# Rework of the PSUM bank plan for the second half's raw attention scores and for the expert gating, with the pacing of the per-expert weight spreads

A Trainium2 kernel in raw Bass, reviewed for correctness before it was run.

## The reference

~~~python
import numpy as np
import jax
import jax.numpy as jnp
def _softmax(x, axis=-1):
    return jax.nn.softmax(x, axis=axis)
def _gelu(x):
    return jax.nn.gelu(x, approximate=True)
def _silu(x):
    return jax.nn.silu(x)
def _sigmoid(x):
    return jax.nn.sigmoid(x)
def _layernorm(x, axis=-1, eps=1e-05):
    m = jnp.mean(x, axis=axis, keepdims=True)
    v = jnp.var(x, axis=axis, keepdims=True)
    return (x - m) / jnp.sqrt(v + eps)
def _scatter_add(tgt, idx, src, axis=0):
    return tgt.at[idx].add(src)
def _segment_sum(src, seg, n):
    return jax.ops.segment_sum(src, seg, n)
kernel_name = 'mk_conv_attn_hybrid_d2_conv_nchw512_r4_4c7895'
def setup_inputs(seed: int=0):
    np.random.seed(seed)
    _w = jnp.asarray
    def _rec_inputs():
        import jax
        import jax.numpy as jnp
        _gk = jax.random.key(seed)
        x = 7.22e-05 + 1 * jax.random.normal(jax.random.fold_in(_gk, 1), (4, 128, 16, 16), jnp.float32)
        return x
    x = _rec_inputs()
    def _L0_conv_setup():
        import jax, jax.numpy as jnp
        import numpy as np
        B, C, H, W = (4, 128, 16, 16)
        C8 = C // 8
        key = jax.random.key(seed)
        ks = jax.random.split(key, 8)
        s = 0.02
        return {'x': jax.random.normal(ks[0], (B, C, H, W), dtype=jnp.float32), 'wq': jax.random.normal(ks[1], (C8, C), dtype=jnp.float32) * s, 'bq': jax.random.normal(ks[2], (C8,), dtype=jnp.float32) * s, 'wk': jax.random.normal(ks[3], (C8, C), dtype=jnp.float32) * s, 'bk': jax.random.normal(ks[4], (C8,), dtype=jnp.float32) * s, 'wv': jax.random.normal(ks[5], (C, C), dtype=jnp.float32) * s, 'bv': jax.random.normal(ks[6], (C,), dtype=jnp.float32) * s, 'gamma': jax.random.normal(ks[7], (1,), dtype=jnp.float32)}
    _L0_conv_all = _L0_conv_setup()
    _L0_conv_in = {k: v for k, v in _L0_conv_all.items() if k in ('wq', 'bq', 'wk', 'bk', 'wv', 'bv', 'gamma')}
    del _L0_conv_all
    def _L1_attn_setup():
        import jax, jax.numpy as jnp
        import numpy as np
        NHEAD = 8
        key = jax.random.key(seed)
        k1, k2, k3, k4 = jax.random.split(key, 4)
        B, N, I, KQ, V = (2, 1024, 128, 128, 128)
        x = jax.random.normal(k1, (B, N, I), dtype=jnp.float32)
        Wk = jax.random.normal(k2, (I, KQ), dtype=jnp.float32) * (1.0 / np.sqrt(I))
        Wq = jax.random.normal(k3, (I, KQ), dtype=jnp.float32) * (1.0 / np.sqrt(I))
        Wv = jax.random.normal(k4, (I, V), dtype=jnp.float32) * (1.0 / np.sqrt(I))
        return {'x': x, 'Wk': Wk, 'Wq': Wq, 'Wv': Wv}
    _L1_attn_all = _L1_attn_setup()
    _L1_attn_in = {k: v for k, v in _L1_attn_all.items() if k in ('Wk', 'Wq', 'Wv')}
    del _L1_attn_all
    def _L1_ffn_setup():
        import jax, jax.numpy as jnp
        import numpy as np
        B, S, D = (8, 512, 128)
        E, K, H = (8, 2, 512)
        key = jax.random.key(seed)
        ks = jax.random.split(key, 6)
        scale = 0.02
        return {'x': jax.random.normal(ks[0], (B, S, D), dtype=jnp.float32), 'gate_w': jax.random.normal(ks[1], (E, D), dtype=jnp.float32) * scale, 'w1': jax.random.normal(ks[2], (E, H, D), dtype=jnp.float32) * scale, 'b1': jax.random.normal(ks[3], (E, H), dtype=jnp.float32) * scale, 'w2': jax.random.normal(ks[4], (E, D, H), dtype=jnp.float32) * scale, 'b2': jax.random.normal(ks[5], (E, D), dtype=jnp.float32) * scale}
    _L1_ffn_all = _L1_ffn_setup()
    _L1_ffn_in = {k: v for k, v in _L1_ffn_all.items() if k in ('gate_w', 'w1', 'b1', 'w2', 'b2')}
    del _L1_ffn_all
    return {'x': x, 'L0_conv_wq': _L0_conv_in['wq'], 'L0_conv_bq': _L0_conv_in['bq'], 'L0_conv_wk': _L0_conv_in['wk'], 'L0_conv_bk': _L0_conv_in['bk'], 'L0_conv_wv': _L0_conv_in['wv'], 'L0_conv_bv': _L0_conv_in['bv'], 'L0_conv_gamma': _L0_conv_in['gamma'], 'L1_attn_Wk': _L1_attn_in['Wk'], 'L1_attn_Wq': _L1_attn_in['Wq'], 'L1_attn_Wv': _L1_attn_in['Wv'], 'L1_ffn_gate_w': _L1_ffn_in['gate_w'], 'L1_ffn_w1': _L1_ffn_in['w1'], 'L1_ffn_b1': _L1_ffn_in['b1'], 'L1_ffn_w2': _L1_ffn_in['w2'], 'L1_ffn_b2': _L1_ffn_in['b2']}
def reference(x, L0_conv_wq, L0_conv_bq, L0_conv_wk, L0_conv_bk, L0_conv_wv, L0_conv_bv, L0_conv_gamma, L1_attn_Wk, L1_attn_Wq, L1_attn_Wv, L1_ffn_gate_w, L1_ffn_w1, L1_ffn_b1, L1_ffn_w2, L1_ffn_b2):
    import jax
    import jax.numpy as jnp
    def _L0_conv_ref(x, wq, bq, wk, bk, wv, bv, gamma):
        import jax, jax.numpy as jnp
        import numpy as np
        B, C, H, W = (4, 128, 16, 16)
        C8 = C // 8
        b, c, h, w = x.shape
        q = jnp.einsum('bchw,oc->bohw', x, wq) + bq[None, :, None, None]
        k = jnp.einsum('bchw,oc->bohw', x, wk) + bk[None, :, None, None]
        v = jnp.einsum('bchw,oc->bohw', x, wv) + bv[None, :, None, None]
        qf = q.reshape(b, c // 8, h * w)
        kf = k.reshape(b, c // 8, h * w)
        energy = jnp.einsum('bci,bcj->bij', qf, kf).reshape(b, h, w, h, w)
        attn = jax.nn.softmax(energy, axis=-1)
        out = jnp.einsum('bchk,bhwkv->bcwv', v, attn)
        return gamma * out + x
    def _L1_attn_ref(x, Wk, Wq, Wv):
        import jax, jax.numpy as jnp
        import numpy as np
        NHEAD = 8
        B, N, _ = x.shape
        H = NHEAD
        k = (x @ Wk).reshape(B, N, H, -1)
        q = (x @ Wq).reshape(B, N, H, -1)
        v = (x @ Wv).reshape(B, N, H, -1)
        dk = k.shape[-1]
        scores = jnp.einsum('bnhd,bmhd->bnmh', k, q) / jnp.sqrt(jnp.asarray(dk, x.dtype))
        attn = jax.nn.softmax(scores, axis=-2)
        out = jnp.einsum('bnmh,bmhd->bnhd', attn, v)
        return out.reshape(B, N, -1)
    def _L1_ffn_ref(x, gate_w, w1, b1, w2, b2):
        import jax, jax.numpy as jnp
        import numpy as np
        B, S, D = (8, 512, 128)
        E, K, H = (8, 2, 512)
        batch, seq, dim = x.shape
        x_flat = x.reshape(-1, dim)
        T = x_flat.shape[0]
        gate_logits = x_flat @ gate_w.T
        topk_vals, topk_idx = jax.lax.top_k(gate_logits, K)
        topk_w = jax.nn.softmax(topk_vals, axis=-1)
        comb = jnp.zeros((T, E), dtype=x_flat.dtype)
        comb = comb.at[jnp.arange(T)[:, None], topk_idx].add(topk_w)
        out = jnp.zeros_like(x_flat)
        for e in range(E):
            h = jax.nn.gelu(x_flat @ w1[e].T + b1[e], approximate=False)
            y = h @ w2[e].T + b2[e]
            out = out + comb[:, e:e + 1] * y
        return out.reshape(batch, seq, dim)
    def _gn(v, G=32, eps=1e-05):
        B_, C_, H_, W_ = v.shape
        g = v.reshape(B_, G, C_ // G, H_, W_)
        m = jnp.mean(g, axis=(2, 3, 4), keepdims=True)
        s = jnp.var(g, axis=(2, 3, 4), keepdims=True)
        return ((g - m) / jnp.sqrt(s + eps)).reshape(v.shape)
    def _ln_c(v, eps=1e-06):
        m = jnp.mean(v, axis=1, keepdims=True)
        s = jnp.var(v, axis=1, keepdims=True)
        return (v - m) / jnp.sqrt(s + eps)
    def _ln_t(v, eps=1e-05):
        m = jnp.mean(v, axis=-1, keepdims=True)
        s = jnp.var(v, axis=-1, keepdims=True)
        return (v - m) / jnp.sqrt(s + eps)
    def _to_tokens(v):
        B_, C_, H_, W_ = v.shape
        return v.reshape(B_, C_, H_ * W_).transpose(0, 2, 1)
    def _from_tokens(t, like):
        B_, C_, H_, W_ = like.shape
        return t.transpose(0, 2, 1).reshape(B_, C_, H_, W_)
    x = _L0_conv_ref(x, L0_conv_wq, L0_conv_bq, L0_conv_wk, L0_conv_bk, L0_conv_wv, L0_conv_bv, L0_conv_gamma)
    t = _to_tokens(x)
    t = t + _L1_attn_ref(_ln_t(t), L1_attn_Wk, L1_attn_Wq, L1_attn_Wv)
    t = t + _L1_ffn_ref(_ln_t(t), L1_ffn_gate_w, L1_ffn_w1, L1_ffn_b1, L1_ffn_w2, L1_ffn_b2)
    x = _from_tokens(t, x)
    return x
_drawn_inputs = setup_inputs
def setup_inputs(seed=0):
    import zlib
    import numpy as np
    out = dict(_drawn_inputs(seed))
    spreads = {}
    factors = {'L0_conv_wq': 8.0,
     'L0_conv_bq': 8.0,
     'L0_conv_wk': 8.0,
     'L0_conv_bk': 8.0,
     'L0_conv_wv': 2.861,
     'L1_ffn_b1': 8.0,
     'L1_ffn_b2': 3.92}
    for name, (base, spread) in spreads.items():
        noise = np.random.default_rng([zlib.crc32(name.encode()), seed]).standard_normal(out[name].shape)
        drawn = base * np.exp(spread * noise) if base else spread * noise
        out[name] = jnp.asarray(drawn.astype(out[name].dtype))
    for name, factor in factors.items():
        out[name] = (out[name] * factor).astype(out[name].dtype)
    return out
~~~

## The kernel before

This version passed the check below.

Parts that the change does not touch are left out, as marked.

~~~python
import numpy as np
import concourse.bass as bass
from concourse import mybir
from concourse.alu_op_type import AluOpType as ALU
from contextlib import ExitStack
B, C, H, W = 4, 128, 16, 16
TOK = H * W
T = B * TOK
HALF = T // 2
NHALF = T // HALF
C8 = C // 8
QK = 32 + C8
HEADS, DK = 8, 16
E, HID = 8, 512
MT = HID // 128
W2N = 2
J = W // W2N
KQ, K4 = 4, 4
TILES = HALF // 128
EPS = 1e-5
GR, HR = 4, 4
BIG = 1e38
RSQRT_MAGIC = float(0x5F3759DF - (1 << 22))
ID0, AVG0, ONE0, MASK0, RANK0, CONSTS = 0, 128, 256, 320, 323, 331
def hybrid_program(nc, x_in, x_kh_in_dram, convw, convb, bv, gamma, attw, gate, w12, b1, b2, consts, out):
    f32, f32r, i32 = mybir.dt.float32, mybir.dt.float32r, mybir.dt.int32
    ACT = mybir.ActivationFunctionType
    AX = mybir.AxisListType
    scratch = nc.dram_tensor("attn_scratch", (KQ, 128, K4 * J * W), f32, kind="Internal").ap()
    with ExitStack() as ctx:
        def sb(name, shape, dt=f32):
            return ctx.enter_context(nc.sbuf_tensor(name, shape, dt))
        def sem(name):
            return ctx.enter_context(nc.semaphore(name))
# ... lines 35 to 58 left out
        A = room[:, 0:2048].rearrange("p (k j v) -> p k j v", k=W, j=J)
        S = room[:, 2048:4096].rearrange("p (q j k v) -> p q j k v", q=KQ, j=J, k=K4)
        AT = room[:, 4096:6144].rearrange("p (t n) -> p t n", t=2)
# ... lines 62 to 89 left out
        G = sb("G", [128, GR, HALF])
        hh = [sb(f"hh{i}", [128, HALF], f32r) for i in range(HR)]
        hl = [sb(f"hl{i}", [128, HALF], f32r) for i in range(HR)]
        part = sb("part", [128, 2, HALF])
        PS = ctx.enter_context(nc.psum_tensor("PS", [128, 8, 512], f32))
        x_in_s = [sem(f"x_in{p}") for p in range(NHALF)]
        x_kh_in, bv_in = sem("x_kh_in"), sem("bv_in")
        convw_in, attw_in, cst_in, w_in = sem("convw_in"), sem("attw_in"), sem("cst_in"), [sem(f"w_in{s}") for s in range(2)]
# ... lines 98 to 110 left out
        v_done, v_ready, vzero = sem("v_done"), sem("v_ready"), sem("vzero")
        raw_done, max_ready, q1_ready = sem("raw_done"), sem("max_ready"), sem("q1_ready")
        nmT_done, nmT_ready = sem("nmT_done"), sem("nmT_ready")
        score_done, prob_ready, pv_done = sem("score_done"), sem("prob_ready"), sem("pv_done")
        rcp_ready, att_ready, t2_ready = sem("rcp_ready"), sem("att_ready"), sem("t2_ready")
        logits_done, x2h_ready, x2l_ready = sem("logits_done"), sem("x2h_ready"), sem("x2l_ready")
        gstep, gap_ready, gexp_ready, comb_ready = sem("gstep"), sem("gap_ready"), sem("gexp_ready"), sem("comb_ready")
        combT_done, combT_ready, bias_done, acc_ready = sem("combT_done"), sem("combT_ready"), sem("bias_done"), sem("acc_ready")
        combB_done, combB_ready = sem("combB_done"), sem("combB_ready")
        wlo1_ready, wlo2_ready, up_done, gelu_done = sem("wlo1_ready"), sem("wlo2_ready"), sem("up_done"), sem("gelu_done")
        hh_ready, hl_ready, down_done = sem("hh_ready"), sem("hl_ready"), sem("down_done")
        part_ready, acc_done, out_sent = sem("part_ready"), sem("acc_done"), sem("out_sent")
        block = ctx.enter_context(nc.Block())
        def cols(p):
            return slice(p * HALF, (p + 1) * HALF)
        RAW_SLOTS = [[(4, 5), (6, 7)], [(6,), (7,)]]
        SCORE_SLOTS = [[(0, 1), (2, 3)], [(4,), (5,), (6,)]]
        PV_BANK = [6, 7, 7, 7]
        SLOTS = [4 // len(RAW_SLOTS[p][0]) for p in range(NHALF)]
        def slots_before(p, n):
            return 4 * sum(SLOTS[:p]) + n * SLOTS[p]
        VISITS = NHALF * E
        LAG = 3
        FREE = 10
        WEIGH_LAG = 8
        MEAN_BANK = [0, 4, 4, 4]
        VAR_BANK = [1, 5, 5, 5]
        QK_BANK = [0, 1, 2, 3]
        V_BANK = [4, 6]
        U_BANK, Y_BANK = (0, 1), (2, 3)
        GATING = [0, 31]
        RAW_STEPS, SCORES, UNIT_STEPS, ATTEND_LAST, NORM = 12, 13, 3, 24, 27
        HH_BY_ACT = SCORES
        LAST_UNIT = 7
        def raw_slots(n):
            if n >= RAW_STEPS:
                return []
            per_step = TILES * SLOTS[1] / RAW_STEPS
            return [(TILES + r // SLOTS[1], r % SLOTS[1]) for r in range(int(n * per_step), int((n + 1) * per_step))]
        def scores_unit(n):
            u, rest = divmod(n - SCORES, UNIT_STEPS)
            return 4 + u if rest == 0 and 0 <= u < 4 else None
        def attend_unit(n):
            return LAST_UNIT if n == ATTEND_LAST else scores_unit(n - UNIT_STEPS) if n < ATTEND_LAST else None
        def spread_experts(g):
            return range(E)[4 * (g - 7):4 * (g - 6)] if g >= 7 else []
        @block.sync
        def _(sp):
            for p in range(NHALF):
                sp.dma_start(x_sb[:, cols(p)], x_in[:, cols(p)]).then_inc(x_in_s[p], 16)
            sp.dma_start(x_kh[:, :], x_kh_in_dram).then_inc(x_kh_in, 16)
            sp.dma_start(attw_sb[:, :], attw).then_inc(attw_in, 16)
            def visit_weights(k, s):
                e = k % E if isinstance(k, int) else k - E
                if not (isinstance(k, int) and k < 2):
                    sp.wait_ge(wlo2_ready, k - 1)
                sp.dma_start(raw[s][:, :], w12[bass.ds(e, 1), :, :].rearrange("a p n -> (a p) n")).then_inc(w_in[s], 16)
                if not (isinstance(k, int) and k < 2):
# ... lines 169 to 183 left out
            with sp.Fori(FREE // 2, VISITS // 2) as i:
                for s in range(2):
                    visit_weights(2 * i + s, s)
            for p in range(NHALF):
                sp.wait_ge(acc_done, E * (p + 1))
                sp.dma_start(out[:, cols(p)], t2[:, cols(p)]).then_inc(out_sent, 16)
            sp.wait_ge(out_sent, 16 * NHALF)
        @block.gpsimd
        def _(pool):
# ... lines 193 to 204 left out
            def accumulate(k, s, p):
                pool.wait_ge(part_ready, k + 1)
                if isinstance(k, int) and k % E == 0:
                    pool.wait_ge(acc_ready, p + 1)
                if not (isinstance(k, int) and k == 0):
                    pool.wait_ge(acc_done, k)
                nc.gpsimd.tensor_tensor(t2[:, cols(p)], t2[:, cols(p)], part[:, s, :], ALU.add).then_inc(acc_done, 1)
            for k in range(2):
                low_weights(k, k, 0)
# ... lines 214 to 232 left out
        def _(act):
# ... lines 234 to 238 left out
            act.dma_start(gate_sb[:, :], gate).then_inc(cst_in, 16)
            act.dma_start(b2_sb[:, :], b2).then_inc(cst_in, 16)
            act.wait_ge(convw_in, 32)
            for p in range(NHALF):
# ... lines 243 to 255 left out
            def norm_square(n):
                act.wait_ge(dev_ready, n + 1)
                nc.scalar.activation(sq[:, cols(n % 2)], dev[:, cols(n % 2)], ACT.Square).then_inc(sq_ready, 1)
            def high_weights(k, s, n):
                if n == 0:
                    act.wait_ge(w_in[s], 8 * (k - s) + 16)
                if not (isinstance(k, int) and k < 2):
                    act.wait_ge((up_done, down_done)[n], MT * (k - 1))
                nc.scalar.activation(wst[s][2 * n][:, :], raw[s][:, n * HID:(n + 1) * HID], ACT.Copy)\
                    .then_inc((whi1_ready, whi2_ready)[n], 1)
            def high_part(p, n):
                g = n % 2
                act.wait_ge(qkv_done, 4 * p + n + 1)
                if n < 2:
                    nc.scalar.activation(kh[g][:, cols(p)], PS[:, QK_BANK[n], :], ACT.Copy).then_inc(hi_ready, 1)
                else:
                    if p:
                        act.wait_ge(lo_ready, n + 1)
                    nc.scalar.activation(qh[g][:, :], PS[:, QK_BANK[n], :], ACT.Copy).then_inc(hi_ready, 1)
                    nc.scalar.activation(q1[g][:, cols(p)], PS[:, QK_BANK[n], :], ACT.Identity, scale=hi_mask,
                                         bias=row16).then_inc(q1_ready, 1)
            def exps(u, s):
                p = u // 4
                banks = SCORE_SLOTS[p][(SLOTS[p] * (u % 4) + s) % len(SCORE_SLOTS[p])]
                w = len(banks)
                act.wait_ge(score_done, slots_before(p, u % 4) + s + 1)
                if u >= 2:
                    act.wait_ge(pv_done, u - 1)
                nc.scalar.activation(probs[:, u % 2, w * s:w * s + w, :, :].rearrange("p a b c -> p (a b c)"),
                                     PS[:, banks[0]:banks[0] + w, :].rearrange("p a b -> p (a b)"), ACT.Exp,
                                     scale=DK ** -0.5).then_inc(prob_ready, 1)
            def gate_exp(p):
                act.wait_ge(gap_ready, p + 1)
                nc.scalar.activation(g_s[:, 4, :], g_s[:, 3, :], ACT.Exp).then_inc(gexp_ready, 1)
            def comb_copy(p, e):
                act.wait_ge(combB_done, p * E + e + 1)
                nc.scalar.activation(combB[:, p, e, :], PS[:, 4 + e % 2, :], ACT.Copy).then_inc(combB_ready, 1)
            def gelu(n, k, s):
                if s % MT == 0:
                    act.wait_ge(b1_in[s // MT], 8 * (k - s // MT) + 16)
                act.wait_ge(up_done, n + 1)
                if not (isinstance(n, int) and n < GR):
                    act.wait_ge(hl_ready, n - GR + 1)
                bias = b1c[s // MT][:, s % MT:s % MT + 1]
                if isinstance(n, int) and n < HH_BY_ACT:
                    if n >= HR:
                        act.wait_ge(down_done, n - HR + 1)
                    nc.scalar.activation(hh[s % HR][:, :], PS[:, U_BANK[s % 2], :], ACT.Gelu, bias=bias)\
                        .then_inc(hh_ready, 1)
                nc.scalar.activation(G[:, s % GR, :], PS[:, U_BANK[s % 2], :], ACT.Gelu, bias=bias)\
                    .then_inc(gelu_done, 1)
            for k in range(2):
# ... lines 308 to 313 left out
            for u in range(4):
                for s in range(SLOTS[0]):
                    exps(u, s)
                if u == 0:
# ... lines 318 to 354 left out
        def _(dve):
# ... lines 356 to 361 left out
            for i in range(2):
                dve.wait_ge(vT_done, i + 1)
                nc.vector.tensor_tensor(vT[:, 4 * i:4 * i + 4, :],
                                        PS[:, 4 + i, :].rearrange("p (a c) -> p a c", c=C),
                                        bv_sb[:, :].unsqueeze(1).broadcast_to([128, 4, C]), ALU.add).then_inc(vT_ready, 1)
            dve.wait_ge(energy_done, 1)
            En = PS[:, 0:4, :].rearrange("p a b -> p (a b)").rearrange("p (j k v) -> p j k v", j=J, k=W)
# ... lines 369 to 374 left out
            def sums(q):
                dve.wait_ge(exp_ready, q + 1)
                nc.vector.tensor_reduce(csum[:, q], A[:, q * K4:(q + 1) * K4, :, :].rearrange("p k j v -> p (k j) v"),
                                        AX.X, ALU.add).then_inc(csum_ready, 1)
                dve.wait_ge(csum_ready, q + 1)
                nc.vector.reciprocal(crcp[:, q], csum[:, q]).then_inc(crcp_ready, 1)
# ... lines 381 to 386 left out
            for p in range(NHALF):
# ... lines 388 to 391 left out
                nc.vector.scalar_tensor_tensor(
                    t1[:, cols(p)].rearrange("p (b n) -> p b n", b=2), PS[:, 4 + 2 * p:6 + 2 * p, 0:TOK],
                    gamma_sb[:, 0:1], x_sb[:, cols(p)].rearrange("p (b n) -> p b n", b=2),
                    ALU.mult, ALU.add).then_inc(t1_ready, 1)
            steps = [0]
            def then(ins):
                steps[0] += 1
                ins.then_inc(gstep, 1)
# ... lines 400 to 405 left out
            def norm_rstd(n):
                dve.wait_ge(var_done, n + 1)
                then(nc.vector.tensor_scalar(nv[:, :], PS[:, VAR_BANK[n], 0:TILES], 0.5, 0.5 * EPS, ALU.mult, ALU.add))
                then(nc.vector.tensor_scalar(ny[:, :].bitcast(i32), nv[:, :].bitcast(i32), -0.5, RSQRT_MAGIC,
                                             ALU.mult, ALU.add))
                for k in range(3):
                    then(nc.vector.tensor_tensor(na[:, :], ny[:, :], ny[:, :], ALU.mult))
                    then(nc.vector.scalar_tensor_tensor(na[:, :], na[:, :], -1.0, nv[:, :], ALU.mult, ALU.mult))
                    last = nc.vector.scalar_tensor_tensor(ny[:, :], na[:, :], 1.5, ny[:, :], ALU.add, ALU.mult)
                    if k < 2:
                        then(last)
                last.then_inc(rstd_ready, 1)
            def norm_out(n):
                dve.wait_ge(spread_done, n + 1)
                nc.vector.tensor_tensor(xn[:, cols(n % 2)], dev[:, cols(n % 2)], PS[:, VAR_BANK[n], :],
                                        ALU.mult).then_inc(xn_ready, 1)
            def low_part(p, n):
                g = n % 2
                dve.wait_ge(hi_ready, 4 * p + n + 1)
                if n < 2:
                    nc.vector.tensor_tensor(kl[g][:, cols(p)], PS[:, QK_BANK[n], :], kh[g][:, cols(p)].bitcast(f32),
                                            ALU.subtract).then_inc(lo_ready, 1)
                else:
                    dve.wait_ge(q1_ready, 2 * p + g + 1)
                    nc.vector.scalar_tensor_tensor(qs[g][:, cols(p)], qh[g][:, :].bitcast(f32), lo_mask,
                                                   PS[:, QK_BANK[n], :], ALU.mult, ALU.add).then_inc(lo_ready, 1)
            def values(p):
                dve.wait_ge(v_done, p + 1)
                dst = vpad[:, TILES * p:TILES * (p + 1), :, :].rearrange("p t h c -> p (t h c)")\
                    .rearrange("p (th r) -> p th r", r=64)
                src = PS[:, V_BANK[p], :].rearrange("p (th r) -> p th r", r=32)
                for par in range(2):
                    nc.vector.tensor_copy(dst[:, :, 48 * par:48 * par + DK], src[:, :, DK * par:DK * (par + 1)])\
                        .then_inc(v_ready, 1)
            def raw_max(t, s):
                p = t // TILES
                n = slots_before(p, t % TILES) + s
                banks = RAW_SLOTS[p][n % 2]
                w = len(banks)
                dve.wait_ge(raw_done, n + 1)
                cols16 = nmx[:, :, t, :].rearrange("p g (j c) -> p j g c", c=32)[:, w * s:w * s + w, :, DK]
                nc.vector.tensor_reduce(cols16, PS[:, banks[0]:banks[0] + w, :].rearrange("p b (g m) -> p b g m", g=2),
                                        AX.X, ALU.max, negate=True).then_inc(max_ready, 1)
            def max_rows(p):
                for g in range(2):
                    dve.wait_ge(nmT_done, 2 * p + g + 1)
                    nc.vector.tensor_tensor(kl[g][:, cols(p)], kl[g][:, cols(p)].bitcast(f32), PS[:, 4 + g, :],
                                            ALU.add).then_inc(nmT_ready, 1)
            def attend(b):
                tok = slice(b * TOK, (b + 1) * TOK)
# ... lines 456 to 459 left out
                dve.wait_ge(att_ready, b + 1)
                nc.vector.tensor_tensor(t2[:, tok], t1[:, tok], att[:, b % 2, :], ALU.add).then_inc(t2_ready, 1)
            def split_x2(p):
                dve.wait_ge(xn_ready, NHALF + p + 1)
                nc.vector.tensor_copy(x2h[:, cols(p)], xn[:, cols(p)]).then_inc(x2h_ready, 1)
                dve.wait_ge(x2h_ready, p + 1)
                nc.vector.tensor_tensor(x2l[:, cols(p)], xn[:, cols(p)], x2h[:, cols(p)].bitcast(f32), ALU.subtract)\
                    .then_inc(x2l_ready, 1)
            def spread(v):
                return v.unsqueeze(2).broadcast_to([128, TILES, E])
            def first_of(logits, top, onehot):
                then(nc.vector.tensor_reduce(top, logits, AX.X, ALU.max))
                then(nc.vector.tensor_tensor(g_eq[:, :, :], logits, spread(top), ALU.is_equal))
                then(nc.vector.tensor_tensor(g_key[:, :, :], g_eq[:, :, :],
                                             rank.unsqueeze(1).broadcast_to([128, TILES, E]), ALU.mult))
                then(nc.vector.tensor_reduce(g_s[:, 2, :], g_key[:, :, :], AX.X, ALU.max))
                then(nc.vector.tensor_tensor(onehot, g_key[:, :, :], spread(g_s[:, 2, :]), ALU.is_equal))
            def top_two(p, stage):
                if stage == 0:
                    dve.wait_ge(logits_done, p + 1)
                    then(nc.vector.tensor_copy(lg[:, :, :].rearrange("p t e -> p (t e)"), PS[:, 4, 0:TILES * E]))
                    first_of(lg[:, :, :], g_s[:, 0, :], g_oh1[:, :, :])
                elif stage == 1:
                    then(nc.vector.scalar_tensor_tensor(g_l2[:, :, :], g_oh1[:, :, :], -BIG, lg[:, :, :],
                                                        ALU.mult, ALU.add))
                    first_of(g_l2[:, :, :], g_s[:, 1, :], g_oh2[:, :, :])
                elif stage == 2:
                    nc.vector.tensor_tensor(g_s[:, 3, :], g_s[:, 1, :], g_s[:, 0, :], ALU.subtract)\
                        .then_inc(gap_ready, 1)
                else:
                    dve.wait_ge(gexp_ready, p + 1)
                    then(nc.vector.tensor_scalar(g_s[:, 5, :], g_s[:, 4, :], 1.0, None, ALU.add))
                    then(nc.vector.reciprocal(g_s[:, 6, :], g_s[:, 5, :]))
                    then(nc.vector.tensor_tensor(g_s[:, 7, :], g_s[:, 4, :], g_s[:, 6, :], ALU.mult))
                    then(nc.vector.tensor_tensor(g_oh1[:, :, :], g_oh1[:, :, :], spread(g_s[:, 6, :]), ALU.mult))
                    then(nc.vector.tensor_tensor(g_oh2[:, :, :], g_oh2[:, :, :], spread(g_s[:, 7, :]), ALU.mult))
                    nc.vector.tensor_tensor(comb[:, p], g_oh1[:, :, :], g_oh2[:, :, :], ALU.add)\
                        .then_inc(comb_ready, 1)
            def comb_rows(p):
                dve.wait_ge(combT_done, p + 1)
                nc.vector.tensor_copy(combT[:, cols(p)], PS[0:E, 5, :]).then_inc(combT_ready, 1)
            def bias_sum(p):
                dve.wait_ge(bias_done, p + 1)
                nc.vector.tensor_tensor(t2[:, cols(p)], t2[:, cols(p)], PS[:, 4, :], ALU.add).then_inc(acc_ready, 1)
            def parts(n, s):
                dve.wait_ge(gelu_done, n + 1)
                if not (isinstance(n, int) and n < HR):
                    dve.wait_ge(down_done, n - HR + 1)
                if not (isinstance(n, int) and n < HH_BY_ACT):
                    nc.vector.tensor_copy(hh[s % HR][:, :], G[:, s % GR, :]).then_inc(hh_ready, 1)
                dve.wait_ge(hh_ready, n + 1)
                nc.vector.tensor_tensor(hl[s % HR][:, :], G[:, s % GR, :], hh[s % HR][:, :].bitcast(f32), ALU.subtract)\
                    .then_inc(hl_ready, 1)
            def weigh(k, s):
                dve.wait_ge(down_done, MT * (k + 1))
                if isinstance(k, int):
                    if k < 2:
                        dve.wait_ge(combB_ready, k + 1)
                    else:
                        dve.wait_ge(acc_done, k - 1)
                        dve.wait_ge(combB_ready, k + 1)
                    weights = combB[:, k // E, k % E, :]
                else:
                    dve.wait_ge(acc_done, k - 1)
                    weights = combB[:, 1, bass.ds(k - E, 1), :].rearrange("p a t -> p (a t)")
                nc.vector.tensor_tensor(part[:, s, :], PS[:, Y_BANK[s], :], weights, ALU.mult).then_inc(part_ready, 1)
            norm_dev(0)
            norm_rstd(0)
# ... lines 528 to 532 left out
            for t in range(TILES):
                for s in range(SLOTS[0]):
                    raw_max(t, s)
            max_rows(0)
# ... lines 537 to 549 left out
            for n in range(MT * FREE):
# ... lines 551 to 553 left out
                if n >= WEIGH_LAG and n % MT == 0:
                    k = (n - WEIGH_LAG) // MT
                    weigh(k, k % 2)
                for p in range(NHALF):
                    g = n - GATING[p]
                    for stage, at in enumerate((0, 1, 2, 3)):
                        if g == at:
                            top_two(p, stage)
                    if g == 5:
                        comb_rows(p)
                    if g == 6:
                        bias_sum(p)
                if n == RAW_STEPS:
                    max_rows(1)
                if attend_unit(n - 1) in (5, 7):
                    attend(attend_unit(n - 1) // 2)
                if n == NORM:
                    norm_dev(3)
                if n == NORM + 1:
                    norm_rstd(3)
                if n == NORM + 2:
                    norm_out(3)
                    split_x2(1)
            with dve.Fori(FREE // 2, VISITS // 2) as i:
                for s in range(2 * MT):
# ... lines 579 to 581 left out
            for k in range(VISITS - WEIGH_LAG // MT, VISITS):
                weigh(k, k % 2)
        @block.tensor
        def _(pe):
            mm = nc.tensor.matmul
            pe.wait_ge(convw_in, 32)
            for p in range(NHALF):
                pe.wait_ge(x_in_s[p], 16)
                mm(PS[0:QK, p, :], convw_sb[:, 0:QK], x_sb[:, cols(p)], start=True, stop=True).then_inc(proj_done, 1)
            pe.wait_ge(x_kh_in, 16)
            for b in range(B):
                for kt in range(2):
                    i = 2 * b + kt
                    toks = x_kh[:, i * 128:(i + 1) * 128]
                    last = mm(PS[:, 4 + i // 4, (i % 4) * C:(i % 4 + 1) * C], toks, convw_sb[:, QK:QK + C],
                              start=True, stop=True)
                if b % 2:
                    last.then_inc(vT_done, 1)
            pe.wait_ge(cq_ready, B)
            pe.wait_ge(ck_ready, NHALF)
            for j in range(J):
                for b in range(B):
# ... lines 604 to 616 left out
            def norm_mean(n):
                p = n % 2
                pe.wait_ge((t1_ready, t2_ready)[n // 2], 2 * (p + 1) if n // 2 else p + 1)
                if n == 1:
                    pe.wait_ge(nmT_ready, 2)
                mm(PS[:, MEAN_BANK[n], :], avg, (t1, t2)[n // 2][:, cols(p)], start=True, stop=True)\
                    .then_inc(mean_done, 1)
            def norm_var(n):
                pe.wait_ge(sq_ready, n + 1)
                for t in range(TILES):
                    last = mm(PS[:, VAR_BANK[n], t:t + 1],
                              sq[:, n % 2 * HALF + t * 128:n % 2 * HALF + (t + 1) * 128], avg[:, 0:1],
                              start=True, stop=True)
                last.then_inc(var_done, 1)
            def norm_spread(n):
                pe.wait_ge(rstd_ready, n + 1)
                for t in range(TILES):
                    last = nc.tensor.transpose(PS[:, VAR_BANK[n], t * 128:(t + 1) * 128],
                                               ny[:, t:t + 1].broadcast_to([128, 128]), ident)
                last.then_inc(spread_done, 1)
            def project(p, n):
                if n == 0:
                    pe.wait_ge(xn_ready, p + 1)
                mm(PS[:, QK_BANK[n], :], attw_sb[:, n * 128:(n + 1) * 128], xn[:, cols(p)], start=True, stop=True)\
                    .then_inc(qkv_done, 1)
            def project_v(p):
                for t in range(TILES):
                    last = mm(PS[:, V_BANK[p], t * 128:(t + 1) * 128],
                              xn[:, p * HALF + t * 128:p * HALF + (t + 1) * 128],
                              attw_sb[:, 512:640], start=True, stop=True)
                last.then_inc(v_done, 1)
            def head_rows(j):
                return slice(32 * j, 32 * j + 32)
            def raw_scores(t, s):
                p, b = t // TILES, t // 2
                n = slots_before(p, t % TILES) + s
                if s == 0 and t % TILES == 0:
                    pe.wait_ge(lo_ready, 4 * (p + 1))
                    pe.wait_ge(v_ready, 2 * (p + 1))
                if n == 1:
                    pe.wait_ge(t1_ready, 2)
                if n % (4 * SLOTS[0]) >= 2 or n >= slots_before(1, 0) + 2:
                    pe.wait_ge(max_ready, n - 1)
                banks = RAW_SLOTS[p][n % 2]
                for a, bank in enumerate(banks):
                    j = len(banks) * s + a
                    for g in range(2):
                        last = mm(PS[:, bank, g * TOK:(g + 1) * TOK], kh[g][head_rows(j), t * 128:(t + 1) * 128],
                                  qs[g][head_rows(j), b * TOK:(b + 1) * TOK], start=True, stop=True)
                last.then_inc(raw_done, 1)
            def max_transpose(p):
                pe.wait_ge(max_ready, slots_before(p, 4))
                if p:
                    pe.wait_ge(combB_ready, E)
                for g in range(2):
                    for t in range(TILES):
                        last = nc.tensor.transpose(PS[:, 4 + g, t * 128:(t + 1) * 128], nmx[:, g, TILES * p + t, :],
                                                   ident)
                    last.then_inc(nmT_done, 1)
            def scores(u, s):
                b, g, p = u // 2, u % 2, u // 4
                pe.wait_ge(nmT_ready, 4 if p else g + 1)
                n = slots_before(p, u % 4) + s
                if n - len(SCORE_SLOTS[p]) >= slots_before(p, 0):
                    pe.wait_ge(prob_ready, n - len(SCORE_SLOTS[p]) + 1)
                tok = slice(b * TOK, (b + 1) * TOK)
                slots = SCORE_SLOTS[p]
                banks = slots[(SLOTS[p] * (u % 4) + s) % len(slots)]
                for a, bank in enumerate(banks):
                    rows = head_rows(len(banks) * s + a)
                    for mt in range(2):
                        o = PS[:, bank, mt * TOK:(mt + 1) * TOK]
                        m = slice(b * TOK + mt * 128, b * TOK + (mt + 1) * 128)
                        mm(o, qs[g][rows, m], kh[g][rows, tok], start=True, stop=False)
                        last = mm(o, q1[g][rows, m], kl[g][rows, tok], start=False, stop=True)
                last.then_inc(score_done, 1)
            def attend(u, sums):
                b, g, p = u // 2, u % 2, u // 4
                if not sums:
                    pe.wait_ge(prob_ready, slots_before(p, u % 4 + 1))
                    if g == 0 and b >= 1 and PV_BANK[b] == PV_BANK[b - 1]:
                        pe.wait_ge(t2_ready, b)
                for mt in range(2):
                    for j in range(4):
                        wt = ones_par[:, g, :] if sums else vpad[:, 2 * b + mt, 2 * j + g, :]
                        last = mm(PS[head_rows(j), PV_BANK[b], sums * TOK:(sums + 1) * TOK], wt,
                                  probs[:, u % 2, j, mt, :], start=(not sums and g == 0 and mt == 0),
                                  stop=(g == 1 and mt == 1), skip_group_check=True)
                if sums:
                    last.then_inc(pv_done, 1)
            def logits(p):
                pe.wait_ge(xn_ready, NHALF + p + 1)
                for t in range(TILES):
                    last = mm(PS[:, 4, t * E:(t + 1) * E], xn[:, p * HALF + t * 128:p * HALF + (t + 1) * 128],
                              gate_sb[:, :], start=True, stop=True)
                last.then_inc(logits_done, 1)
            def comb_rows(p):
                pe.wait_ge(comb_ready, p + 1)
                for t in range(TILES):
                    last = nc.tensor.transpose(PS[0:E, 5, t * 128:(t + 1) * 128], comb[:, p, t, :], ident)
                last.then_inc(combT_done, 1)
            def bias_product(p):
                pe.wait_ge(combT_ready, p + 1)
                mm(PS[:, 4, :], b2_sb[:, :], combT[:, cols(p)], start=True, stop=True).then_inc(bias_done, 1)
            def comb_spread(p, e):
                if e < 2:
                    pe.wait_ge(acc_ready, p + 1)
                else:
                    pe.wait_ge(combB_ready, p * E + e - 1)
                for t in range(TILES):
                    last = nc.tensor.transpose(PS[:, 4 + e % 2, t * 128:(t + 1) * 128],
                                               comb[:, p, t, e:e + 1].broadcast_to([128, 128]), ident)
                last.then_inc(combB_done, 1)
            def up(n, k, s):
                w, m = wst[s // MT], s % MT
                p = k // E if isinstance(k, int) else 1
                if m == 0:
                    pe.wait_ge(wlo1_ready, k + 1)
                if not (isinstance(n, int) and n < 2):
                    pe.wait_ge(gelu_done, n - 1)
                if isinstance(n, int) and n % (MT * E) == 0:
                    pe.wait_ge(x2l_ready, p + 1)
                if isinstance(n, int) and n == 0:
                    pe.wait_ge(lo_ready, 8)
                o, ms = PS[:, U_BANK[s % 2], :], slice(m * 128, (m + 1) * 128)
                mm(o, w[0][:, ms], x2h[:, cols(p)], start=True, stop=False)
                mm(o, w[0][:, ms], x2l[:, cols(p)], start=False, stop=False)
                mm(o, w[1][:, ms], x2h[:, cols(p)], start=False, stop=True).then_inc(up_done, 1)
            def down(n, k, s):
                w, m = wst[s // MT], s % MT
# ... lines 747 to 750 left out
                pe.wait_ge(hl_ready, n + 1)
                o, ms = PS[:, Y_BANK[s // MT], :], slice(m * 128, (m + 1) * 128)
                mm(o, w[2][:, ms], hh[s % HR][:, :], start=(m == 0), stop=False)
                mm(o, w[3][:, ms], hh[s % HR][:, :], start=False, stop=False)
                mm(o, w[2][:, ms], hl[s % HR][:, :], start=False, stop=(m == MT - 1)).then_inc(down_done, 1)
            pe.wait_ge(cst_in, 48)
            norm_mean(0)
# ... lines 758 to 769 left out
            for u in range(4):
# ... lines 771 to 776 left out
                if u < 3:
                    for s in range(SLOTS[0]):
                        scores(u + 1, s)
                attend(u, 0)
# ... lines 781 to 789 left out
            for n in range(MT * FREE):
                for t, s in raw_slots(n):
                    raw_scores(t, s)
                up(n, n // MT, n % (2 * MT))
                for p in range(NHALF):
                    g = n - GATING[p]
                    if g == 0:
                        logits(p)
                    if g == 5:
                        comb_rows(p)
                    if g == 6:
                        bias_product(p)
                    for e in spread_experts(g):
                        comb_spread(p, e)
                if n == RAW_STEPS:
                    max_transpose(1)
                if scores_unit(n):
                    for s in range(3):
                        scores(scores_unit(n), s)
                if n == NORM:
                    norm_mean(3)
                if n == NORM + 1:
                    norm_var(3)
                if n >= LAG:
                    down(n - LAG, (n - LAG) // MT, (n - LAG) % (2 * MT))
                if scores_unit(n):
                    scores(scores_unit(n), 3)
                if attend_unit(n):
                    attend(attend_unit(n), 0)
                    attend(attend_unit(n), 1)
                if n == NORM + 2:
                    norm_spread(3)
            with pe.Fori(FREE // 2, VISITS // 2) as i:
                for s in range(2 * MT):
                    up(2 * MT * i + s, 2 * i + s // MT, s)
                    back = (s - LAG) % (2 * MT)
                    down(2 * MT * i + s - LAG, 2 * i + (s - LAG) // MT, back)
            for n in range(MT * VISITS - LAG, MT * VISITS):
                down(n, n // MT, n % (2 * MT))
def kernel(**inputs):
# ... lines 830 to 832 left out
    def by_parity(w):
        w = w.reshape(C, HEADS // 2, 2, 1, DK).transpose(0, 2, 1, 3, 4)
        return np.broadcast_to(w, (C, 2, HEADS // 2, 2, DK)).reshape(C, 256)
    consts = np.zeros((128, CONSTS), np.float32)
    consts[:, ID0:ID0 + 128] = np.eye(128)
# ... lines 838 to 863 left out
    args = [nc.dram_tensor(k, v.shape, mybir.dt.from_np(v.dtype), kind="ExternalInput").ap()
            for k, v in arrays.items()]
    out = nc.dram_tensor("out", (C, T), mybir.dt.float32, kind="ExternalOutput").ap()
# ... lines 867 to 870 left out
~~~

## The change

The raw-score pass of the second half gets a third PSUM slot, so the tensor engine can run further ahead of the vector engine's maxima. To free that bank, all gating products (logits, combine rows, bias product, per-expert spreads) are gathered in one `GATE_BANK`. The spreads are paced at two experts per step, placed on either side of the down product. Slot indexing and back-pressure are generalised to the length of each `RAW_SLOTS` list, and `RAW0` names the step at which the pass starts.

~~~diff
--- before.py
+++ after.py
@@ -122,9 +122,9 @@
         part_ready, acc_done, out_sent = sem("part_ready"), sem("acc_done"), sem("out_sent")
         block = ctx.enter_context(nc.Block())
         def cols(p):
             return slice(p * HALF, (p + 1) * HALF)
-        RAW_SLOTS = [[(4, 5), (6, 7)], [(6,), (7,)]]
+        RAW_SLOTS = [[(4, 5), (6, 7)], [(5,), (6,), (7,)]]
         SCORE_SLOTS = [[(0, 1), (2, 3)], [(4,), (5,), (6,)]]
         PV_BANK = [6, 7, 7, 7]
         SLOTS = [4 // len(RAW_SLOTS[p][0]) for p in range(NHALF)]
         def slots_before(p, n):
@@ -136,15 +136,16 @@
         MEAN_BANK = [0, 4, 4, 4]
         VAR_BANK = [1, 5, 5, 5]
         QK_BANK = [0, 1, 2, 3]
         V_BANK = [4, 6]
-        U_BANK, Y_BANK = (0, 1), (2, 3)
+        U_BANK, Y_BANK, GATE_BANK = (0, 1), (2, 3), 4
         GATING = [0, 31]
-        RAW_STEPS, SCORES, UNIT_STEPS, ATTEND_LAST, NORM = 12, 13, 3, 24, 27
-        HH_BY_ACT = SCORES
+        RAW0, RAW_STEPS, SCORES, UNIT_STEPS, ATTEND_LAST, NORM = 0, 12, 13, 3, 24, 27
+        HH_BY_ACT = 13
         LAST_UNIT = 7
         def raw_slots(n):
-            if n >= RAW_STEPS:
+            n -= RAW0
+            if n < 0 or n >= RAW_STEPS:
                 return []
             per_step = TILES * SLOTS[1] / RAW_STEPS
             return [(TILES + r // SLOTS[1], r % SLOTS[1]) for r in range(int(n * per_step), int((n + 1) * per_step))]
         def scores_unit(n):
@@ -152,9 +153,9 @@
             return 4 + u if rest == 0 and 0 <= u < 4 else None
         def attend_unit(n):
             return LAST_UNIT if n == ATTEND_LAST else scores_unit(n - UNIT_STEPS) if n < ATTEND_LAST else None
         def spread_experts(g):
-            return range(E)[4 * (g - 7):4 * (g - 6)] if g >= 7 else []
+            return range(E)[2 * (g - 7):2 * (g - 7 + 1)] if g >= 7 else []
         @block.sync
         def _(sp):
             for p in range(NHALF):
                 sp.dma_start(x_sb[:, cols(p)], x_in[:, cols(p)]).then_inc(x_in_s[p], 16)
@@ -288,9 +289,9 @@
                 act.wait_ge(gap_ready, p + 1)
                 nc.scalar.activation(g_s[:, 4, :], g_s[:, 3, :], ACT.Exp).then_inc(gexp_ready, 1)
             def comb_copy(p, e):
                 act.wait_ge(combB_done, p * E + e + 1)
-                nc.scalar.activation(combB[:, p, e, :], PS[:, 4 + e % 2, :], ACT.Copy).then_inc(combB_ready, 1)
+                nc.scalar.activation(combB[:, p, e, :], PS[:, GATE_BANK, :], ACT.Copy).then_inc(combB_ready, 1)
             def gelu(n, k, s):
                 if s % MT == 0:
                     act.wait_ge(b1_in[s // MT], 8 * (k - s // MT) + 16)
                 act.wait_ge(up_done, n + 1)
@@ -439,9 +440,9 @@
                         .then_inc(v_ready, 1)
             def raw_max(t, s):
                 p = t // TILES
                 n = slots_before(p, t % TILES) + s
-                banks = RAW_SLOTS[p][n % 2]
+                banks = RAW_SLOTS[p][(n - slots_before(p, 0)) % len(RAW_SLOTS[p])]
                 w = len(banks)
                 dve.wait_ge(raw_done, n + 1)
                 cols16 = nmx[:, :, t, :].rearrange("p g (j c) -> p j g c", c=32)[:, w * s:w * s + w, :, DK]
                 nc.vector.tensor_reduce(cols16, PS[:, banks[0]:banks[0] + w, :].rearrange("p b (g m) -> p b g m", g=2),
@@ -476,9 +477,9 @@
                 then(nc.vector.tensor_tensor(onehot, g_key[:, :, :], spread(g_s[:, 2, :]), ALU.is_equal))
             def top_two(p, stage):
                 if stage == 0:
                     dve.wait_ge(logits_done, p + 1)
-                    then(nc.vector.tensor_copy(lg[:, :, :].rearrange("p t e -> p (t e)"), PS[:, 4, 0:TILES * E]))
+                    then(nc.vector.tensor_copy(lg[:, :, :].rearrange("p t e -> p (t e)"), PS[:, GATE_BANK, 0:TILES * E]))
                     first_of(lg[:, :, :], g_s[:, 0, :], g_oh1[:, :, :])
                 elif stage == 1:
                     then(nc.vector.scalar_tensor_tensor(g_l2[:, :, :], g_oh1[:, :, :], -BIG, lg[:, :, :],
                                                         ALU.mult, ALU.add))
@@ -496,12 +497,12 @@
                     nc.vector.tensor_tensor(comb[:, p], g_oh1[:, :, :], g_oh2[:, :, :], ALU.add)\
                         .then_inc(comb_ready, 1)
             def comb_rows(p):
                 dve.wait_ge(combT_done, p + 1)
-                nc.vector.tensor_copy(combT[:, cols(p)], PS[0:E, 5, :]).then_inc(combT_ready, 1)
+                nc.vector.tensor_copy(combT[:, cols(p)], PS[0:E, GATE_BANK, :]).then_inc(combT_ready, 1)
             def bias_sum(p):
                 dve.wait_ge(bias_done, p + 1)
-                nc.vector.tensor_tensor(t2[:, cols(p)], t2[:, cols(p)], PS[:, 4, :], ALU.add).then_inc(acc_ready, 1)
+                nc.vector.tensor_tensor(t2[:, cols(p)], t2[:, cols(p)], PS[:, GATE_BANK, :], ALU.add).then_inc(acc_ready, 1)
             def parts(n, s):
                 dve.wait_ge(gelu_done, n + 1)
                 if not (isinstance(n, int) and n < HR):
                     dve.wait_ge(down_done, n - HR + 1)
@@ -562,9 +563,9 @@
                     if g == 5:
                         comb_rows(p)
                     if g == 6:
                         bias_sum(p)
-                if n == RAW_STEPS:
+                if n == RAW0 + RAW_STEPS:
                     max_rows(1)
                 if attend_unit(n - 1) in (5, 7):
                     attend(attend_unit(n - 1) // 2)
                 if n == NORM:
@@ -654,11 +655,13 @@
                     pe.wait_ge(lo_ready, 4 * (p + 1))
                     pe.wait_ge(v_ready, 2 * (p + 1))
                 if n == 1:
                     pe.wait_ge(t1_ready, 2)
-                if n % (4 * SLOTS[0]) >= 2 or n >= slots_before(1, 0) + 2:
-                    pe.wait_ge(max_ready, n - 1)
-                banks = RAW_SLOTS[p][n % 2]
+                slots = RAW_SLOTS[p]
+                at = n - slots_before(p, 0)
+                if at >= len(slots):
+                    pe.wait_ge(max_ready, n - len(slots) + 1)
+                banks = slots[at % len(slots)]
                 for a, bank in enumerate(banks):
                     j = len(banks) * s + a
                     for g in range(2):
                         last = mm(PS[:, bank, g * TOK:(g + 1) * TOK], kh[g][head_rows(j), t * 128:(t + 1) * 128],
@@ -706,26 +709,23 @@
                     last.then_inc(pv_done, 1)
             def logits(p):
                 pe.wait_ge(xn_ready, NHALF + p + 1)
                 for t in range(TILES):
-                    last = mm(PS[:, 4, t * E:(t + 1) * E], xn[:, p * HALF + t * 128:p * HALF + (t + 1) * 128],
+                    last = mm(PS[:, GATE_BANK, t * E:(t + 1) * E], xn[:, p * HALF + t * 128:p * HALF + (t + 1) * 128],
                               gate_sb[:, :], start=True, stop=True)
                 last.then_inc(logits_done, 1)
             def comb_rows(p):
                 pe.wait_ge(comb_ready, p + 1)
                 for t in range(TILES):
-                    last = nc.tensor.transpose(PS[0:E, 5, t * 128:(t + 1) * 128], comb[:, p, t, :], ident)
+                    last = nc.tensor.transpose(PS[0:E, GATE_BANK, t * 128:(t + 1) * 128], comb[:, p, t, :], ident)
                 last.then_inc(combT_done, 1)
             def bias_product(p):
                 pe.wait_ge(combT_ready, p + 1)
-                mm(PS[:, 4, :], b2_sb[:, :], combT[:, cols(p)], start=True, stop=True).then_inc(bias_done, 1)
+                mm(PS[:, GATE_BANK, :], b2_sb[:, :], combT[:, cols(p)], start=True, stop=True).then_inc(bias_done, 1)
             def comb_spread(p, e):
-                if e < 2:
-                    pe.wait_ge(acc_ready, p + 1)
-                else:
-                    pe.wait_ge(combB_ready, p * E + e - 1)
+                pe.wait_ge(*((combB_ready, p * E + e) if e else (acc_ready, p + 1)))
                 for t in range(TILES):
-                    last = nc.tensor.transpose(PS[:, 4 + e % 2, t * 128:(t + 1) * 128],
+                    last = nc.tensor.transpose(PS[:, GATE_BANK, t * 128:(t + 1) * 128],
                                                comb[:, p, t, e:e + 1].broadcast_to([128, 128]), ident)
                 last.then_inc(combB_done, 1)
             def up(n, k, s):
                 w, m = wst[s // MT], s % MT
@@ -798,11 +798,11 @@
                     if g == 5:
                         comb_rows(p)
                     if g == 6:
                         bias_product(p)
-                    for e in spread_experts(g):
+                    for e in spread_experts(g)[:1]:
                         comb_spread(p, e)
-                if n == RAW_STEPS:
+                if n == RAW0 + RAW_STEPS:
                     max_transpose(1)
                 if scores_unit(n):
                     for s in range(3):
                         scores(scores_unit(n), s)
@@ -811,8 +811,11 @@
                 if n == NORM + 1:
                     norm_var(3)
                 if n >= LAG:
                     down(n - LAG, (n - LAG) // MT, (n - LAG) % (2 * MT))
+                for p in range(NHALF):
+                    for e in spread_experts(n - GATING[p])[1:]:
+                        comb_spread(p, e)
                 if scores_unit(n):
                     scores(scores_unit(n), 3)
                 if attend_unit(n):
                     attend(attend_unit(n), 0)
~~~

## The check

The check is the build for the chip, then a run in the instruction-level simulator with its race detector on. The run must end, and the outputs must be finite and agree with the reference within bounds. The ways it can end:

A. it passes
B. a data race: two accesses to the same memory (SBUF, PSUM or DRAM) that nothing orders, a PSUM bank conflict among them
C. a semaphore race: a wait that different increments can meet, or an increment or clear that is not ordered with a wait and can change what the wait sees
D. deadlock or hang: instructions wait on each other for ever, whether the build finds the cycle, the simulator stops, or the run times out
E. NaN or inf turns up in an output or on the way
F. wrong values: finite, but they differ from the reference by more than the check allows
G. a read of memory that was never written or still holds another tile's data, or an access out of bounds
H. the build refuses the kernel: no space, an operand or instruction that the hardware rules do not allow, or a check of the builder such as low-precision accumulation
I. the chip stops the program with an error

## The review, before the run

**Raw-score ring.** `SLOTS` stays [2, 4], so half 1 has global slots 8..23 on banks 5, 6, 7. Slot n reuses the bank of slot n-3. `pe.wait_ge(max_ready, n - len(slots) + 1)` waits for n-2, which is exactly the reduction of slot n-3. For half 0 the wait is n-1 with two slots, as before. `raw_max` uses the same index. Safe inside the ring.

**First entry into the ring: least trust.** The first three slots of half 1 take no `max_ready` wait. They rely on `lo_ready >= 8`, `v_ready >= 4` and whatever the PE waited for earlier.
- Bank 6 (slot 9) was `V_BANK[1]`, and `v_ready` covers it.
- Bank 7 (slot 10) held PV of batch 1. `norm_mean(2)` waits for `t2_ready` 2, which covers it.
- Bank 5 (slot 8) is new here and is `VAR_BANK[2]`. `norm_spread(2)` writes it. DVE `norm_out(2)` reads all of it, from `PS[:, VAR_BANK[n], :]`.

`raw_slots(0)` yields one slot, and `raw_scores(4, 0)` is issued before `up(0)` and before `logits(0)`. The PE waits that imply `norm_out(2)` is done are `x2l_ready` in `up` and `xn_ready >= 3` in `logits`. Both come after the bank 5 write.

The order holds only if DVE runs `norm_out(2)` before `low_part(1, 3)` or `values(1)`. Those lines are not shown. The projections of half 1 need only `xn_ready` 2, while norm 2 runs a chain of mean, square, variance, rstd and spread. `norm_out(2)` is therefore most likely the later one. Then PE matmuls overwrite bank 5 while DVE reads it. The Trainium skill's PSUM page says two engines on the same bank and quadrant collide, and that the hardware does not arbitrate. The old banks 6 and 7 did not have this problem.

**Gate bank 4.** Logits wait for `xn_ready`, and their copy-out precedes `comb_ready`. The combine rows are read before `combT_ready`, the bias product before `acc_ready`. Each spread e > 0 waits for `combB_ready` p*8+e, the copy of the previous expert. One bank is correctly serialised. `max_transpose(1)` at step 12 waits for `max_ready` 24 and `combB_ready` 8, which covers banks 4 and 5.

**Spread count: a second, certain defect.** `spread_experts` now needs g = 7..10. For half 0 these are steps 7..10. For half 1, `GATING[1] = 31` puts them at steps 38..41, but the loop is `range(MT * FREE)` = 0..39. Only g = 7 and 8 run, so experts 0..3 are spread and experts 4..7 never are. The old four per step just fitted.

If ACT's hidden loop also uses `spread_experts`, `combB_ready` stops at 12. In the rolled loop, `weigh` has no `combB_ready` wait and reads `combB[:, 1, 4]` and `[:, 1, 5]` at k = 12 and 13. These are unwritten, or stale if `combB` shares `room`. After the loop, `weigh(14)` waits for `combB_ready` 15, which never comes. If ACT copies all eight instead, it waits for ever on `combB_done`.

So this version cannot pass. The question is which fault shows first. The bank 5 overlap occurs at step 0, long before the missing experts matter.

**Deadlock in the split spreads.** At step 7, spread 1 comes after `down(4)`, which needs `hl_ready` 5. That comes from gelu 4, earlier in ACT's order. No new cycle in the visible code before the tail.

**Found safe.**
- Matmul flags: every raw and gate product is `start=True, stop=True`. Nothing accumulates across the shared bank.
- Shapes and dtypes: unchanged; only bank numbers move.
- `HH_BY_ACT = 13` equals the old `SCORES`, and `RAW0 = 0` leaves the schedule unchanged.
- Numerics: the same products and maxima.

Chances: A 2%, B 59%, C 2%, D 17%, E 8%, F 2%, G 9%, H 0%, I 1%.

Forecast: B.

## The result

The version deadlocked.

~~~text
DeadlockException: Deadlock detected!
simulate(): machine quiescent with 6 timeline(s) still parked — deadlock:
  core 0 I-1430: parked on SemWait { wait: SyncWait { sync_type: semaphore, id: 172, ant_name: Some("combB_ready"), wait_mode: sem_ge_imm, wait_value: Some(15), wait_reg: None }, receive_overhead_ns: 7 }
  core 0 I-1433: parked on DeviceAcquire { device: Engine { engine: DVE, component: WAIT_STAGE }, role: OTHER, parts: DeviceParts { mask: 65535, mode: 0 } }
  core 0 I-154: parked on SemWait { wait: SyncWait { sync_type: semaphore, id: 181, ant_name: Some("acc_done"), wait_mode: sem_ge_imm, wait_value: Some(16), wait_reg: None }, receive_overhead_ns: 0 }
  core 0 I-2525: parked on SemWait { wait: SyncWait { sync_type: semaphore, id: 97, ant_name: Some("barrier_Pool_Activation_PE_DVE_SP_release"), wait_mode: sem_ge_imm, wait_value: Some(1), wait_reg: None }, receive_overhead_ns: 4 }
  core 0 I-2527: parked on SemWait { wait: SyncWait { sync_type: semaphore, id: 97, ant_name: Some("barrier_Pool_Activation_PE_DVE_SP_release"), wait_mode: sem_ge_imm, wait_value: Some(1), wait_reg: None }, receive_overhead_ns: 12 }
  core 0 I-281: parked on SemWait { wait: SyncWait { sync_type: semaphore, id: 180, ant_name: Some("part_ready"), wait_mode: sem_ge_imm, wait_value: Some(15), wait_reg: None }, receive_overhead_ns: 8 }
  The program has branches, so an instruction said to be still to come may never run.
  Core 0: DVE is stuck at I-1430 (TensorTensor, kernel.py:526): combB_ready (Sem172) is 12 and must be >= 15. Everything found on this core that adds to it has run; ACT I-637 (Activation, kernel.py:293) is the last in program order.
  Core 0: PE is stuck at I-2527 (EventSemaphore, just after kernel.py:755): barrier_Pool_Activation_PE_DVE_SP_release (Sem97) is 0 and must be >= 1. PL I-2534 (EventSemaphore) would add 4, but comes 7 instructions after I-281, where PL is stuck.
  Core 0: ACT is stuck at I-2525 (EventSemaphore, just after kernel.py:306): barrier_Pool_Activation_PE_DVE_SP_release (Sem97) is 0 and must be >= 1. PL I-2534 (EventSemaphore) would add 4, but comes 7 instructions after I-281, where PL is stuck.
  Core 0: PL is stuck at I-281 (EventSemaphore, just before kernel.py:212): part_ready (Sem180) is 14 and must be >= 15. DVE I-1430 (TensorTensor, kernel.py:526) would add 1, but DVE is stuck at it; 1 more instruction would add to it.
[cut]
~~~

## The repair

A later version passed the same check. Against the failing version:

~~~diff
--- before.py
+++ after.py
@@ -125,19 +125,19 @@
             return slice(p * HALF, (p + 1) * HALF)
         RAW_SLOTS = [[(4, 5), (6, 7)], [(5,), (6,), (7,)]]
         SCORE_SLOTS = [[(0, 1), (2, 3)], [(4,), (5,), (6,)]]
         PV_BANK = [6, 7, 7, 7]
         SLOTS = [4 // len(RAW_SLOTS[p][0]) for p in range(NHALF)]
         def slots_before(p, n):
             return 4 * sum(SLOTS[:p]) + n * SLOTS[p]
         VISITS = NHALF * E
         LAG = 3
-        FREE = 10
+        FREE = 12
         WEIGH_LAG = 8
         MEAN_BANK = [0, 4, 4, 4]
         VAR_BANK = [1, 5, 5, 5]
         QK_BANK = [0, 1, 2, 3]
         V_BANK = [4, 6]
         U_BANK, Y_BANK, GATE_BANK = (0, 1), (2, 3), 4
         GATING = [0, 31]
         RAW0, RAW_STEPS, SCORES, UNIT_STEPS, ATTEND_LAST, NORM = 0, 12, 13, 3, 24, 27
         HH_BY_ACT = 13
~~~

## Why

The fault is a count of loop steps. The change spreads two experts per step instead of four: `return range(E)[2 * (g - 7):2 * (g - 7 + 1)] if g >= 7 else []`. Eight experts now need four gating steps, g = 7 to 10, where two were enough before.

`GATING = [0, 31]` and `FREE = 10` stayed as they were. The spreads are issued only in the unrolled loop, `for n in range(MT * FREE):`, which is n = 0 to 39.

- **Half 0:** g = 7 to 10 is n = 7 to 10. All eight experts are spread.
- **Half 1:** g = 7 to 10 is n = 38 to 41. Only steps 38 and 39 exist, so experts 0 to 3 are spread and 4 to 7 never are.
- **Before the change:** four per step at n = 38 and 39 just fitted.

`combB_ready` therefore ends at 8 + 4 = 12. The tool gives that number and says everything that adds to it has run. ACT's last increment is at kernel.py:293. ACT and PE are both parked at the closing barrier, so ACT's copies are just as short as PE's spreads.

The loop that issues ACT's copies is among the lines left out, but the final count of 12 matches the 12 spreads that PE issues. DVE's waiter stands after its rolled loop: `for k in range(VISITS - WEIGH_LAG // MT, VISITS)`, which is k = 14 and 15. `weigh(14)` takes `dve.wait_ge(combB_ready, k + 1)`, that is 15, which nothing left can supply. There is no cycle, only increments that were never emitted.

The other engines follow. Pool's `accumulate` for k = 14 waits for `part_ready` 15, which stands at 14. The wait for `acc_done` 16 is SP's output wait for half 1, `E * (p + 1)`.

The hang shows only at k = 14 because the rolled loop weighs k = 8 to 13 in the branch without a `combB_ready` wait. `part_ready` at 14 shows that visits 12 and 13 were weighed, with `combB` entries 4 and 5 of half 1, which no copy had written. What those bytes held is not settled.

The repair is one line, `FREE = 12`. The unrolled loop becomes n = 0 to 47, so steps 40 and 41 exist, all eight experts are spread and `combB_ready` reaches 16. Visits 8 and 9 move into the unrolled part, where `weigh` does wait for `combB_ready`, and the rolled loop becomes `Fori(6, 8)`. Because `FREE // 2` is used as a trip bound, 12 is the next even value.

This is a cure. The wait is untouched, the missing producers exist, and the version passed the check, values included. An earlier `GATING[1]`, 29 or less, would by the same count also fit four steps into 40, but moved alone it would deadlock. `logits(1)` waits for `xn_ready` 4, which needs `norm_out(3)`, and PE issues `norm_spread(3)` at the end of step `NORM + 2` = 29, after `logits(1)` in its order. `NORM` would have to move as well; none of this was run.

The raw-score ring, `GATE_BANK`, `RAW0` and the split of the spreads around `down` are not the cause; the repair leaves them alone.

## On a chip

The chip would hang as well: DVE would wait for ever on a semaphore value that no instruction supplies, and half 1 would never be sent out. This rests on the count in the code and on the Trainium skill's page "Debugging Trainium Hangs", which lists unsatisfiable semaphore waits among the causes of kernel hangs.

## The review in hindsight

The review named the cause exactly and chose another letter. Under "a second, certain defect" it counted steps 38 to 41 against a loop that ends at 39, got `combB_ready` 12, and named `weigh(14)` waiting for 15. It then gave D only 17%.

The step that went wrong is "`norm_out(2)` is therefore most likely the later one", followed by "The bank 5 overlap occurs at step 0, long before the missing experts matter." The order of `norm_out(2)` against `low_part(1, 3)` and `values(1)` lies in lines left out, as the review itself said. A likelihood was then treated as the first failure, ahead of a fault proved by arithmetic. The repaired version keeps bank 5 in the ring, the same `raw_scores` waits and `RAW0` = 0, and it passed with the race detector on. The bank 5 suspicion is therefore not borne out.

The visible code could not settle the bank 5 order. It did settle the missing increments, so the forecast belonged on D. Of the review's two cases for ACT, the first is what happened. Its remark that visits 12 and 13 read uncopied entries fits `part_ready` at 14, although no such read was the reported failure.

## What to carry to other kernels

When work is slowed from several items per step to fewer, count the last step it now needs against the end of the loop that issues it, for the latest starting offset. Then compare the total of increments with the largest wait, tail loops after a rolled loop included. A rolled branch that omits the wait can let earlier consumers run on missing data, so the hang may show visits later than the shortage. A shortage that visible code proves should outweigh a race that depends on lines not seen.
